# A change to a kernel

A Trainium2 kernel in Tile for eight cores. Each change is traced through the code before it is run; then its result is given, and at the end why.

## The inputs

The reference program's inputs, by name, type and shape, before any split over the cores:

~~~text
L0_attn_hidden_states: bfloat16 [2, 512, 512]
L0_attn_in_proj_w: bfloat16 [18560, 512]
L0_attn_conv_w: bfloat16 [10240, 1, 4]
L0_attn_conv_b: bfloat16 [10240]
L0_attn_dt_bias: bfloat16 [128]
L0_attn_A_log: bfloat16 [128]
L0_attn_D: bfloat16 [128]
L0_attn_norm_weight: bfloat16 [8192]
L0_attn_out_proj_w: bfloat16 [512, 8192]
L0_ffn_W_base: bfloat16 [512, 512]
L0_ffn_b_base: bfloat16 [512]
L0_ffn_W_router: bfloat16 [8, 512]
L0_ffn_A: bfloat16 [8, 16, 512]
L0_ffn_B: bfloat16 [8, 512, 16]
~~~

## The kernel

This version passes the check below.

~~~python
from concourse import mybir
import concourse.bass as bass
F32 = mybir.dt.float32
BF = mybir.dt.bfloat16
ALU = mybir.AluOpType
ACT = mybir.ActivationFunctionType
AX = mybir.AxisListType
CORES = ("core_a", "core_b", "hbm")
GROUPS = [list(range(8))]
NB, L, D = 2, 512, 512
NT = 8
EPS = 1e-5
PE_PAIRS = (0,)
NA = 6
def input_shard_spec():
    return {
        "L0_attn_out_proj_w": (None, CORES),
        "L0_attn_dt_bias": (CORES,),
        "L0_attn_A_log": (CORES,),
        "L0_attn_D": (CORES,),
        "L0_attn_norm_weight": (CORES,),
    }
def kernel(tc, ins, outs):
    nc = tc.nc
    out = outs[0]
    x_d = ins["L0_attn_hidden_states"]
    w_d = ins["L0_attn_in_proj_w"]
    cw_d = ins["L0_attn_conv_w"]
    cb_d = ins["L0_attn_conv_b"]
    wo_d = ins["L0_attn_out_proj_w"]
    pid = nc.partition_id()
    import contextlib
    with contextlib.ExitStack() as st:
        cst = st.enter_context(tc.tile_pool(name="cst", bufs=1))
        w1 = st.enter_context(tc.tile_pool(name="w1", bufs=1))
        w2 = st.enter_context(tc.tile_pool(name="w2", bufs=2))
        psA = st.enter_context(tc.tile_pool(name="psA", bufs=2, space=bass.MemoryType.PSUM))
        psB = st.enter_context(tc.tile_pool(name="psB", bufs=2, space=bass.MemoryType.PSUM))
        def A_(shape=(128, 1024), dt=F32):
            return psA.tile(list(shape), dt, name="pA", tag="pA")
        psn = [0]
        def B_(shape=(128, 512), dt=F32, tag=None):
            if tag is None:
                tag = ("pB", "pT", "pB", "pO")[psn[0] % 4]
                psn[0] += 1
            return psB.tile(list(shape), dt, name=tag, tag=tag, bufs=2 if tag == "pB" else 1)
        def G_(shape=(128, 512), dt=F32):
            return B_(shape, dt, "pB")
        def T_(shape=(128, 512), dt=F32):
            return B_(shape, dt, "pT")
        def O_(shape=(128, 512), dt=F32):
            return B_(shape, dt, "pO")
        early = contextlib.ExitStack()
        stg = early.enter_context(tc.tile_pool(name="stg", bufs=3))
        ea = early.enter_context(tc.tile_pool(name="ea", bufs=1))
        ewk = early.enter_context(tc.tile_pool(name="ewk", bufs=2))
        x2d = x_d.rearrange("b l d -> (b l) d")
        xown = ea.tile([128, D], BF, name="xown")
        nc.sync.dma_start(out=xown[:], in_=x2d[bass.ds(pid * 128, 128), :])
        xc0 = ea.tile([128, 2, D], BF, name="xc0")
        for b in range(NB):
            nc.sync.dma_start(out=xc0[:, b, :], in_=x_d[b, 0:128, :])
        def wraw(src, n=4, pool=stg, tag="wraw"):
            t_ = pool.tile([128, n, 4 * D // n], BF, name="wraw", tag=tag)
            nc.sync.dma_start(out=t_[:], in_=src)
            return t_
        wbc = ea.tile([128, 2, D], BF, name="wbc")
        wdt = ea.tile([16, D], BF, name="wdt")
        nc.sync.dma_start(out=wbc[:, 0, :], in_=w_d[bass.ds(16384 + pid * 128, 128), :])
        nc.sync.dma_start(out=wbc[:, 1, :], in_=w_d[bass.ds(17408 + pid * 128, 128), :])
        wh = [wraw(w_d[bass.ds(8192 + pid * 1024, 512), :].rearrange("(t p) d -> p t d", p=128))]
        cw = cst.tile([128, 10, 4], BF, name="cw")
        cbbc = cst.tile([128, 2], BF, name="cbbc")
        cbh = cst.tile([128, 8], BF, name="cbh")
        Dt = cst.tile([128, 8], BF, name="Dt")
        small = cst.tile([128, 3, 16], BF, name="small")
        cw2 = cw_d.rearrange("c o k -> c (o k)")
        nc.sync.dma_start(out=cw[:, 0, :], in_=cw2[bass.ds(8192 + pid * 128, 128), :])
        nc.sync.dma_start(out=cw[:, 1, :], in_=cw2[bass.ds(9216 + pid * 128, 128), :])
        nc.sync.dma_start(out=wdt[:], in_=w_d[bass.ds(18432 + pid * 16, 16), :])
        nc.sync.dma_start(out=cbbc[:, 0:1], in_=cb_d[bass.ds(8192 + pid * 128, 128)].unsqueeze(1))
        nc.sync.dma_start(out=cbbc[:, 1:2], in_=cb_d[bass.ds(9216 + pid * 128, 128)].unsqueeze(1))
        nc.sync.dma_start(out=small[:, 0, :], in_=ins["L0_attn_dt_bias"][:].unsqueeze(0).to_broadcast([128, 16]))
        nc.sync.dma_start(out=small[:, 1, :], in_=ins["L0_attn_A_log"][:].unsqueeze(0).to_broadcast([128, 16]))
        nc.sync.dma_start(out=cw[:, 2:10, :], in_=cw2[bass.ds(pid * 1024, 1024), :].rearrange("(t p) k -> p t k", p=128))
        identf = ea.tile([128, 128], F32, name="identf")
        ident = cst.tile([128, 128], BF, name="ident")
        tri = ea.tile([128, 128], F32, name="tri")
        stri = ea.tile([128, 128], F32, name="stri")
        onesf = ea.tile([128, 128], F32, name="onesf")
        maskb = cst.tile([128, 128], BF, name="maskb")
        ones1 = cst.tile([1, 128], BF, name="ones1")
        onec = cst.tile([128, 1], BF, name="onec")
        mhalf = cst.tile([128, 8], F32, name="mhalf")
        nc.gpsimd.memset(onesf[:], 1.0)
        nc.gpsimd.memset(mhalf[:], -0.5)
        nc.gpsimd.affine_select(out=ident[:], in_=onesf[:], pattern=[[-1, 128]], compare_op=ALU.is_equal, fill=0.0, base=0, channel_multiplier=1)
        nc.gpsimd.affine_select(out=identf[:], in_=onesf[:], pattern=[[-1, 128]], compare_op=ALU.is_equal, fill=0.0, base=0, channel_multiplier=1)
        nc.gpsimd.affine_select(out=tri[:], in_=onesf[:], pattern=[[1, 128]], compare_op=ALU.is_ge, fill=0.0, base=0, channel_multiplier=-1)
        nc.gpsimd.affine_select(out=stri[:], in_=onesf[:], pattern=[[-1, 128]], compare_op=ALU.is_gt, fill=0.0, base=0, channel_multiplier=1)
        nc.vector.tensor_copy(out=maskb[:], in_=tri[:])
        nc.vector.memset(ones1[:], 1.0)
        nc.vector.memset(onec[:], 1.0)
        dg0 = ea.tile([128, 4, 4, 128], BF, name="dg0")
        DI = {0: 0, 1: 1}
        for p_ in PE_PAIRS:
            for j in range(2):
                DI[2 + 2 * p_ + j] = len(DI)
        dg = cst.tile([128, len(DI), 4, 128], BF, name="dg")
        def dgt(t):
            return dg[:, DI[t]] if t in DI else dg0[:, t - 6]
        def diag(t):
            for k in range(4):
                nc.vector.tensor_scalar(out=dgt(t)[:, k, :], in0=ident[:], scalar1=cw[:, t, k:k + 1], scalar2=None, op0=ALU.mult)
        xnA = cst.tile([128, 8, 512], BF, name="xnA")
        xnv = xnA[:].rearrange("p (b c) (k l) -> p b c k l", b=2, k=4)
        def xr(c, k):
            return xnv[:, :, c, k, :]
        def lnorm():
            s6 = ea.tile([128, 6], F32, name="s6")
            mv = ea.tile([128, 2], F32, name="mv")
            ve = ea.tile([128, 1], F32, name="ve")
            rs = ea.tile([128, 1], F32, name="rs")
            xn = ea.tile([128, D], BF, name="xn")
            xo = ea.tile([128, 512], BF, name="xo")
            nc.vector.bn_stats(out=s6[:], in_=xown[:])
            nc.vector.bn_aggr(out=mv[:], in_=s6[:])
            nc.vector.tensor_scalar(out=ve[:], in0=mv[:, 1:2], scalar1=EPS, scalar2=None, op0=ALU.add)
            nc.gpsimd.tensor_tensor(out=rs[:], in0=ve[:], in1=mhalf[:, 0:1], op=ALU.pow)
            nc.vector.tensor_scalar(out=xn[:], in0=xown[:], scalar1=mv[:, 0:1], scalar2=rs[:], op0=ALU.subtract, op1=ALU.mult)
            pt = B_((128, 512), BF)
            for k in range(4):
                last = nc.tensor.transpose(pt[:, k * 128:(k + 1) * 128], xn[:, k * 128:(k + 1) * 128], ident[:])
            xoi = nc.vector.tensor_copy(out=xo[:], in_=pt[:])
            with tc.collective(replica_groups=GROUPS, shared_outs=[xnA[:]], sems=1, stream="xn") as cc:
                inc = cc.remote_dma_broadcast_einops(xnA[:], xo[:], remote_sem=cc.sems[0], repeat="R p f -> S p R f")
                cc.wait_inc(cc.sems[0], inc, acquire=[xnA[:]])
            return last.ins, xoi.ins
        xn0T = ea.tile([128, 2, 4, 128], BF, name="xn0T")
        def lnorm0():
            s6 = ea.tile([128, 2, 6], F32, name="s60")
            mv = ea.tile([128, 2, 2], F32, name="mv0")
            ve = ea.tile([128, 2], F32, name="ve0")
            rs = ea.tile([128, 2], F32, name="rs0")
            xn = ea.tile([128, 2, D], BF, name="xn0")
            for b in range(NB):
                nc.vector.bn_stats(out=s6[:, b, :], in_=xc0[:, b, :])
            for b in range(NB):
                nc.vector.bn_aggr(out=mv[:, b, :], in_=s6[:, b, :])
            nc.vector.tensor_scalar(out=ve[:], in0=mv[:, :, 1], scalar1=EPS, scalar2=None, op0=ALU.add)
            nc.gpsimd.tensor_tensor(out=rs[:], in0=ve[:], in1=mhalf[:, 0:2], op=ALU.pow)
            for b in range(NB):
                nc.vector.tensor_scalar(out=xn[:, b, :], in0=xc0[:, b, :], scalar1=mv[:, b, 0:1], scalar2=rs[:, b:b + 1], op0=ALU.subtract, op1=ALU.mult)
                pt = A_((128, 512), BF)
                for k in range(4):
                    nc.tensor.transpose(pt[:, k * 128:(k + 1) * 128], xn[:, b, k * 128:(k + 1) * 128], ident[:])
                (nc.scalar.copy if b else nc.vector.tensor_copy)(xn0T[:, b].rearrange("p k l -> p (k l)"), pt[:])
        def xi(c, k):
            return xr(c, k) if c else xn0T[:, :, k, :]
        def wtrans(dst, src, n, pairs=2, ps=None, eng=None):
            for t0 in range(0, n, pairs):
                m = min(pairs, n - t0)
                pt = (ps or B_)((128, 4, m * 128), BF)
                for j in range(m):
                    for k in range(4):
                        nc.tensor.transpose(pt[:, k, j * 128:(j + 1) * 128], src[:, t0 + j, k * 128:(k + 1) * 128], ident[:])
                cp = (nc.scalar.copy if eng is nc.scalar else eng.tensor_copy if eng else nc.any.tensor_copy)(out=dst[:, :, t0 * 128:(t0 + m) * 128], in_=pt[:])
            return cp.ins
        wbcT = cst.tile([128, 4, 256], BF, name="wbcT")
        wdtT = ea.tile([128, 4, 16], BF, name="wdtT")
        whT = cst.tile([128, 4, 1024], BF, name="whT")
        wgT = cst.tile([128, 4, 1024], BF, name="wgT")
        woT = cst.tile([128, 8, 512], BF, name="woT")
        gat = [cst.tile([128, 8, 2, 256 if c in (0, 3) else 384], BF, name=f"gat{c}") for c in range(4)]
        pay = [None] * 4
        CO = 128
        BO = [128, 256, 256]
        hpbc = cst.tile([128, 2, 2, 132], BF, name="hpbc")
        nc.gpsimd.memset(hpbc[:, :, :, 0:4], 0.0)
        def bc_in(c):
            pay[c] = w2.tile([128, 2, 256 if c in (0, 3) else 384], BF, name="pay", tag="pay")
            pb = G_((128, 2, 2, 128))
            for t in range(2):
                for k in range(4):
                    nc.tensor.matmul(pb[:, t], lhsT=wbcT[:, k, t * 128:(t + 1) * 128], rhs=xi(c, k), start=(k == 0), stop=(k == 3))
            hp = hpbc
            if c > 0:
                nc.gpsimd.tensor_copy(out=hp[:, :, :, 0:4], in_=hp[:, :, :, 128:132])
            nc.vector.tensor_copy(out=hp[:, :, :, 4:132], in_=pb[:])
        bct = {}
        def bc_conv(c):
            hp = hpbc
            pcv = G_((128, 2, 2, 128))
            for t in range(2):
                for k in range(4):
                    nc.tensor.matmul(pcv[:, t], lhsT=dg[:, t, k, :], rhs=hp[:, t, :, k + 1:k + 129], start=(k == 0), stop=(k == 3))
            bT = w1.tile([128, 2, 128], BF, name="bT", tag="bT")
            cT = w1.tile([128, 2, 128], BF, name="cT", tag="cT")
            nc.scalar.activation(bT[:], pcv[:, 0], ACT.Silu, bias=cbbc[:, 0:1])
            nc.scalar.activation(cT[:], pcv[:, 1], ACT.Silu, bias=cbbc[:, 1:2])
            bct[c] = bT, cT
        def bc_out(c):
            bT, cT = bct[c]
            pg = G_((128, 2, 128))
            for b in range(2):
                nc.tensor.matmul(pg[:, b, :], lhsT=bT[:, b, :], rhs=cT[:, b, :], start=True, stop=True)
            nc.vector.tensor_tensor(out=pay[c][:, :, 0:128], in0=pg[:], in1=maskb[:].unsqueeze(1).to_broadcast([128, 2, 128]), op=ALU.mult)
            if c > 0:
                nc.gpsimd.tensor_copy(out=pay[c][:, :, CO:CO + 128], in_=cT[:])
            if c < 3:
                pt = G_((128, 2, 128), BF)
                for b in range(2):
                    nc.tensor.transpose(pt[:, b, :], bT[:, b, :], ident[:])
                nc.vector.tensor_copy(out=pay[c][:, :, BO[c]:BO[c] + 128], in_=pt[:])
            with tc.collective(replica_groups=GROUPS, shared_outs=[gat[c][:].rearrange("p r b f -> p r (b f)")], sems=1, stream=f"gat{c}") as cc:
                inc = cc.remote_dma_broadcast_einops(gat[c][:].rearrange("p r b f -> p r (b f)"), pay[c][:].rearrange("p b f -> p (b f)"), remote_sem=cc.sems[0], repeat="R p f -> S p R f")
                cc.wait_inc(cc.sems[0], inc, acquire=[gat[c][:].rearrange("p r b f -> p r (b f)")])
        hph = []
        for p_ in range(4):
            hph.append(cst.tile([128, 2, 2, 132], BF, name=f"hp{p_}"))
            nc.gpsimd.memset(hph[p_][:, :, :, 0:4], 0.0)
        hsT, sgT, hpc = [None] * 4, [None] * 4, {}
        def hs_in(c, p_):
            if hsT[c] is None:
                hsT[c] = w2.tile([128, 8, 2, 128], BF, name="hsT")
            t0 = 2 * p_
            ph = (A_ if c == 0 else G_)((128, 2, 2, 128))
            for j in range(2):
                for k in range(4):
                    nc.tensor.matmul(ph[:, j], lhsT=whT[:, k, (t0 + j) * 128:(t0 + j + 1) * 128], rhs=xi(c, k), start=(k == 0), stop=(k == 3))
            hp = hph[p_]
            if c > 0:
                nc.gpsimd.tensor_copy(out=hp[:, :, :, 0:4], in_=hp[:, :, :, 128:132])
            if c == 0 and p_ < 2:
                nc.any.tensor_copy(out=hp[:, :, :, 4:132], in_=ph[:])
            else:
                nc.scalar.copy(hp[:, :, :, 4:132], ph[:])
        def hs_conv(c, p_):
            t0 = 2 * p_
            hp = hph[p_]
            if (c == 0 and p_ > 1) or p_ in PE_PAIRS:
                pv = (A_ if c == 0 else G_)((128, 2, 2, 128))
                for j in range(2):
                    t = t0 + j
                    for k in range(4):
                        nc.tensor.matmul(pv[:, j], lhsT=dgt(2 + t)[:, k, :], rhs=hp[:, j, :, k + 1:k + 129], start=(k == 0), stop=(k == 3))
                    ai = nc.scalar.activation(hsT[c][:, t], pv[:, j], ACT.Silu, bias=cbh[:, t:t + 1])
            else:
                acc = w2.tile([128, 2, 2, 128], F32, name="acc")
                for j in range(2):
                    t = t0 + j
                    nc.vector.tensor_scalar(out=acc[:, j], in0=hp[:, j, :, 4:132], scalar1=cw[:, 2 + t, 3:4], scalar2=cbh[:, t:t + 1], op0=ALU.mult, op1=ALU.add)
                    for k in range(3):
                        nc.vector.scalar_tensor_tensor(out=acc[:, j], in0=hp[:, j, :, k + 1:k + 129], scalar=cw[:, 2 + t, k:k + 1], in1=acc[:, j], op0=ALU.mult, op1=ALU.add)
                ai = nc.scalar.activation(hsT[c][:, t0:t0 + 2], acc[:], ACT.Silu)
            return ai.ins
        def g_in(c, t0):
            if t0 == 0:
                sgT[c] = w2.tile([128, 8, 2, 128], BF, name="sgT")
            n = 2
            pgt = G_((128, n, 2, 128))
            for j in range(n):
                for k in range(4):
                    nc.tensor.matmul(pgt[:, j], lhsT=wgT[:, k, (t0 + j) * 128:(t0 + j + 1) * 128], rhs=xr(c, k), start=(k == 0), stop=(k == 3))
            return nc.scalar.activation(sgT[c][:, t0:t0 + n], pgt[:], ACT.Silu).ins
        LT = cst.tile([128, NT, 2, 2, 128], BF, name="LT")
        RB = [cst.tile([128, 2, 8, 128], BF, name=f"rb{n}") for n in range(2)]
        mks = []
        for k in range(2):
            mk = ea.tile([128, 128], BF, name=f"mk{k}")
            nc.gpsimd.affine_select(out=mk[:], in_=onesf[:], pattern=[[1, 128]], compare_op=ALU.is_gt, fill=0.0, base=64 - 64 * k, channel_multiplier=-1)
            mks.append(mk)
        dl0 = ea.tile([128, 8], F32, name="dl0")
        delta = ea.tile([128, 8], BF, name="delta")
        nc.gpsimd.affine_select(out=dl0[:], in_=onesf[:, 0:8], pattern=[[-3, 8]], compare_op=ALU.is_ge, fill=0.0, base=-24, channel_multiplier=1)
        nc.gpsimd.affine_select(out=delta[:], in_=dl0[:], pattern=[[3, 8]], compare_op=ALU.is_ge, fill=0.0, base=26, channel_multiplier=-1)
        dmask = ea.tile([128, 8], BF, name="dmask")
        nc.gpsimd.affine_select(out=dl0[:], in_=onesf[:, 0:8], pattern=[[-3, 8]], compare_op=ALU.is_ge, fill=0.0, base=0, channel_multiplier=1)
        nc.gpsimd.affine_select(out=dmask[:], in_=dl0[:], pattern=[[3, 8]], compare_op=ALU.is_ge, fill=0.0, base=2, channel_multiplier=-1)
        negi = ea.tile([128, 64], BF, name="negi")
        nc.gpsimd.affine_select(out=negi[:], in_=onesf[:, 0:64], pattern=[[-1, 64]], compare_op=ALU.is_equal, fill=0.0, base=-64, channel_multiplier=1)
        nc.gpsimd.tensor_scalar(out=negi[64:128, :], in0=negi[64:128, :], scalar1=-1.0e30, scalar2=None, op0=ALU.mult)
        def seg_consts():
            for k in range(2):
                nc.vector.tensor_copy(out=LT[64:128, :, :, k, :].rearrange("p c r s -> p (c r) s"), in_=mks[k][64:128, :].unsqueeze(1).to_broadcast([64, 2 * NT, 128]))
            for n in range(2):
                for r in range(2):
                    nc.gpsimd.tensor_copy(out=RB[n][0:64, r], in_=delta[0:64, :].unsqueeze(2).to_broadcast([64, 8, 128]))
                    nc.gpsimd.tensor_copy(out=RB[n][64:128, r].rearrange("p h (k l) -> p (h k) l", k=2), in_=negi[64:128, :].unsqueeze(1).to_broadcast([64, 16, 64]))
        expA = ea.tile([128, 16], F32, name="expA")
        lastT, xoi = lnorm()
        lnorm0()
        with tc.issue_after(xoi):
            diag(0)
            diag(1)
        wbci = wtrans(wbcT, wbc, 2, eng=nc.scalar)
        pt = B_((128, 4, 16), BF)
        for k in range(4):
            nc.tensor.transpose(pt[:, k, :], wdt[:, k * 128:(k + 1) * 128], ident[0:16, 0:16])
        nc.vector.tensor_copy(out=wdtT[:], in_=pt[:])
        junk = ea.tile([1, 8], BF, name="junk")
        jd = nc.sync.dma_start(out=junk[:], in_=xnA[0:1, :, 0])
        with tc.issue_after(jd.ins):
            wh.append(wraw(w_d[bass.ds(8192 + pid * 1024 + 512, 512), :].rearrange("(t p) d -> p t d", p=128)))
            nc.sync.dma_start(out=cbh[:], in_=cb_d[bass.ds(pid * 1024, 1024)].rearrange("(t p) -> p t", p=128))
            for hf in range(2):
                nc.sync.dma_start(out=Dt[hf * 64:(hf + 1) * 64, :], in_=ins["L0_attn_D"].rearrange("(t two) -> two t", two=2)[hf].unsqueeze(0).to_broadcast([64, 8]))
            wg = [wraw(w_d[bass.ds(pid * 1024 + q * 512, 512), :].rearrange("(t p) d -> p t d", p=128)) for q in range(2)]
            woall = cst.tile([128, 4, 1024], BF, name="woall")
            for q in range(2):
                nc.sync.dma_start(out=woall[:, 2 * q:2 * q + 2, :], in_=wo_d[q * 256:(q + 1) * 256, :].rearrange("(t p) c -> p t c", p=128))
            wb = wraw(ins["L0_ffn_W_base"].rearrange("(t p) d -> p t d", p=128), 4, cst, "wbr")
            nw = cst.tile([128, 8], BF, name="nw")
            nc.sync.dma_start(out=nw[:], in_=ins["L0_attn_norm_weight"][:].rearrange("(t p) -> p t", p=128))
            wa = cst.tile([128, D], BF, name="wa")
            nc.sync.dma_start(out=wa[:], in_=ins["L0_ffn_A"].rearrange("e r d -> (e r) d"))
            wrb = cst.tile([40, D], BF, name="wrb")
            bbc, wr = wrb[0:1], wrb[32:40]
            nc.sync.dma_start(out=wr, in_=ins["L0_ffn_W_router"][:, :])
            nc.sync.dma_start(out=bbc, in_=ins["L0_ffn_b_base"][:].unsqueeze(0))
            wB = cst.tile([128, 4, 8, 16], BF, name="wB")
            for e in range(8):
                nc.sync.dma_start(out=wB[:, :, e, :], in_=ins["L0_ffn_B"][e].rearrange("(t p) r -> p t r", p=128))
            xres = [cst.tile([96, D], BF, name="xresA"), cst.tile([32, D], BF, name="xresB")]
            xs = x_d.rearrange("b (m r) d -> b m r d", r=8)
            for q, (m0, m1) in enumerate(((0, 48), (48, 64))):
                for b in range(NB):
                    m = m1 - m0
                    nc.sync.dma_start(out=xres[q][b * m:(b + 1) * m, :].unsqueeze(1), in_=xs[b, m0:m1, bass.ds(pid, 1), :])
        with tc.issue_after(wbci):
            nc.scalar.activation(expA[:], small[:, 1, :], ACT.Exp)
            spj = ea.tile([128, 1], F32, name="spj")
            nc.scalar.activation(spj[:], expA[:, 0:1], ACT.Softplus)
        with tc.issue_after(xoi):
            seg_consts()
            for t in (2, 3):
                diag(t)
        with tc.issue_after(lastT):
            wtrans(whT[:, :, 0:512], wh[0], 4, eng=nc.scalar)
        bc_in(0)
        hs_in(0, 0)
        pdt = B_((128, NT, 16))
        for i in range(NT):
            for k in range(4):
                mmdt = nc.tensor.matmul(pdt[:, i, :], lhsT=xnv[:, i % 2, i // 2, k, :], rhs=wdtT[:, k, :], start=(k == 0), stop=(k == 3))
        dtr = ea.tile([128, NT, 16], F32, name="dtr")
        nc.vector.tensor_tensor(out=dtr[:], in0=pdt[:], in1=small[:, 0, :].unsqueeze(1).to_broadcast([128, NT, 16]), op=ALU.add)
        wst = cst.tile([128, NT, 16], F32, name="wst")
        dts = wst
        nc.scalar.activation(dts[:], dtr[:], ACT.Softplus)
        dtc = ea.tile([128, NT, 16], F32, name="dtc")
        nc.vector.tensor_scalar(out=dtc[:], in0=dts[:], scalar1=1e-19, scalar2=None, op0=ALU.max)
        lnd = ea.tile([128, NT, 16], F32, name="lnd")
        lndi = nc.scalar.activation(lnd[:], dtc[:], ACT.Ln)
        dtA = ea.tile([128, NT, 16], F32, name="dtA")
        nc.vector.scalar_tensor_tensor(out=dtA[:], in0=dts[:], scalar=-1.0, in1=expA[:].unsqueeze(1).to_broadcast([128, NT, 16]), op0=ALU.mult, op1=ALU.mult)
        dtai = nc.vector.tensor_scalar(out=dtA[:], in0=dtA[:], scalar1=-110.0, scalar2=None, op0=ALU.max)
        hs_in(0, 1)
        dtAf = dtA[:].rearrange("p c h -> p (c h)")
        pc = B_((128, 3, 128))
        nc.tensor.matmul(pc[:, 0, :], lhsT=tri[:], rhs=dtAf, start=True, stop=True)
        nc.tensor.matmul(pc[:, 1, :], lhsT=stri[:], rhs=dtAf, start=True, stop=True)
        mmpc = nc.tensor.matmul(pc[:, 2, :], lhsT=onesf[:], rhs=dtAf, start=True, stop=True)
        with tc.issue_after(lndi.ins):
            bc_conv(0)
        with tc.issue_after(mmpc.ins):
            wtrans(whT[:, :, 512:1024], wh[1], 4, eng=nc.vector)
        with tc.issue_after(dtai.ins):
            for t in range(6, 10):
                diag(t)
        hs_in(0, 2)
        hs_in(0, 3)
        ex = cst.tile([128, 3, NT, 16], F32, name="ex")
        nc.vector.tensor_copy(out=ex[:].rearrange("p t c h -> p (t c h)"), in_=pc[:].rearrange("p t m -> p (t m)"))
        acs = ex[:, 0]
        dec = ex[:, 2]
        dramp = st.enter_context(tc.tile_pool(name="dramp", bufs=1, space=bass.MemoryType.DRAM))
        sdod = dramp.tile([128, 128], BF, name="sdod")
        def sdo_out():
            sdob = w1.tile([128, 128], BF, name="sdob", tag="bT")
            sdot = w1.tile([128, 128], BF, name="sdot", tag="cT")
            nc.gpsimd.tensor_copy(out=sdob[:], in_=ex[:, 0].rearrange("p c h -> p (c h)"))
            pt = B_((128, 128), BF)
            nc.tensor.transpose(pt[:], sdob[:], ident[:])
            nc.vector.tensor_copy(out=sdot[:], in_=pt[:])
            nc.sync.dma_start(out=sdod[:], in_=sdot[:])
        with tc.issue_after(lndi.ins):
            bc_out(0)
            for p_ in (0, 2, 3):
                hsi = hs_conv(0, p_)
        vv = ea.tile([128, NT, 16], F32, name="vv")
        nc.vector.tensor_tensor(out=vv[:], in0=lnd[:], in1=acs, op=ALU.subtract)
        TL = ea.tile([128, NT, 2, 64], BF, name="TL")
        TR = ea.tile([128, NT, 2, 8, 3], BF, name="TR")
        nc.gpsimd.memset(TL[:], 0.0)
        nc.gpsimd.memset(TL[:, :, :, 0:24], 1.0)
        for (eng, T, src) in ((nc.vector, TL[:, :, :, 24:48].rearrange("p c r (h j) -> p c r h j", j=3), vv[:]), (nc.gpsimd, TR[:], acs)):
            v4 = src.rearrange("p c (r h) -> p c r h", r=2)
            r1 = ewk.tile([128, NT, 2, 8], F32, name="r1")
            r2 = ewk.tile([128, NT, 2, 8], F32, name="r2")
            eng.tensor_copy(out=T[:, :, :, :, 0], in_=v4)
            eng.tensor_tensor(out=r1[:], in0=v4, in1=T[:, :, :, :, 0], op=ALU.subtract)
            eng.tensor_copy(out=T[:, :, :, :, 1], in_=r1[:])
            eng.tensor_tensor(out=r2[:], in0=r1[:], in1=T[:, :, :, :, 1], op=ALU.subtract)
            eng.tensor_copy(out=T[:, :, :, :, 2], in_=r2[:])
        TRt = cst.tile([24, NT, 2, 128], BF, name="TRt")
        def ltr(i0, i1):
            n = i1 - i0
            pt = T_((64, n, 2, 128), BF)
            for i in range(n):
                for r in range(2):
                    nc.tensor.transpose(pt[:, i, r, :], TL[:, i0 + i, r, :], ident[:])
            nc.vector.tensor_copy(out=LT[0:64, i0:i1, :, 0, :], in_=pt[:])
            (nc.scalar.copy if i0 else nc.vector.tensor_copy)(LT[0:64, i0:i1, :, 1, :], pt[:])
            pt = O_((24, n, 2, 128), BF)
            for i in range(n):
                for r in range(2):
                    nc.tensor.transpose(pt[:, i, r, :], TR[:, i0 + i, r].rearrange("p h j -> p (h j)"), ident[:])
            nc.vector.tensor_copy(out=TRt[:, i0:i1], in_=pt[:])
        def rbload(i):
            rb = RB[i % 2]
            for h in range(8):
                nc.sync.dma_start(out=rb[3 * h:3 * h + 3, :, h, :], in_=TRt[3 * h:3 * h + 3, i, :, :])
        ltr(0, 2)
        for i in range(2):
            for r in range(2):
                (nc.gpsimd if i + r else nc.vector).tensor_tensor(out=RB[i][0:24, r], in0=TRt[:, i, r, :].unsqueeze(1).to_broadcast([24, 8, 128]), in1=dmask[0:24, :].unsqueeze(2).to_broadcast([24, 8, 128]), op=ALU.mult)
        with tc.issue_after(lndi.ins):
            hsj = hs_conv(0, 1)
        for i0 in (2, 4, 6):
            ltr(i0, i0 + 2)
        for q in range(2):
            wtrans(wgT[:, :, q * 512:(q + 1) * 512], wg[q], 4, ps=G_, eng=nc.vector)
        dD = cst.tile([128, 8, 128], BF, name="dD")
        for t in range(8):
            nc.gpsimd.tensor_scalar(out=dD[:, t, :], in0=ident[:], scalar1=Dt[:, t:t + 1], scalar2=None, op0=ALU.mult)
        d16f = cst.tile([128, 16], F32, name="d16f")
        nc.vector.tensor_reduce(out=d16f[:], in_=identf[:].rearrange("p (j h) -> p h j", h=16), axis=AX.X, op=ALU.add)
        sel = cst.tile([128, 176], BF, name="sel")
        iota8 = cst.tile([128, 8], mybir.dt.uint32, name="iota8")
        wbT = cst.tile([128, 4, 512], BF, name="wbT")
        waT = cst.tile([128, 4, 136], BF, name="waT")
        wBT = cst.tile([128, 512], BF, name="wBT")
        xresT = [cst.tile([128, 4, 96], BF, name="xresTA"), cst.tile([128, 4, 32], BF, name="xresTB")]
        def ffn_c0():
            nc.gpsimd.memset(sel[:], 0.0)
            nc.gpsimd.tensor_copy(out=sel[:, 80:96], in_=d16f[:])
            nc.gpsimd.iota(iota8[:], pattern=[[1, 8]], base=0, channel_multiplier=0, allow_small_or_imprecise_dtypes=True)
        def ffn_cen(w_, n_, p0=0):
            s6 = wk.tile([128, 6], F32, name="s6w")
            mvw = wk.tile([128, 2], F32, name="mvw")
            nc.vector.bn_stats(out=s6[p0:p0 + n_], in_=w_)
            nc.vector.bn_aggr(out=mvw[p0:p0 + n_], in_=s6[p0:p0 + n_])
            nc.vector.tensor_scalar(out=w_, in0=w_, scalar1=mvw[p0:p0 + n_, 0:1], scalar2=None, op0=ALU.subtract)
        def ffn_w0(h):
            for t in (2 * h, 2 * h + 1):
                ffn_cen(wb[:, t, :], 128)
            wtrans(wbT[:, :, h * 256:(h + 1) * 256], wb[:, 2 * h:2 * h + 2, :], 2, ps=G_, eng=nc.vector)
        def ffn_w1():
            ffn_cen(wa[:], 128)
            ffn_cen(wr, 8, 32)
            pt = G_((128, 4, 136), BF)
            for k in range(4):
                nc.tensor.transpose(pt[:, k, 0:128], wa[:, k * 128:(k + 1) * 128], ident[:])
                nc.tensor.transpose(pt[:, k, 128:136], wr[:, k * 128:(k + 1) * 128], ident[32:40, 32:40])
            nc.vector.tensor_copy(out=waT[:], in_=pt[:])
        def ffn_w2():
            for q, n in ((0, 96), (1, 32)):
                pt = G_((128, 4, n), BF)
                for k in range(4):
                    nc.tensor.transpose(pt[:, k, :], xres[q][:, k * 128:(k + 1) * 128], ident[0:n, 0:n])
                nc.vector.tensor_copy(out=xresT[q][:], in_=pt[:])
            pt = G_((128, 512), BF)
            for t in range(4):
                nc.tensor.transpose(pt[:, t * 128:(t + 1) * 128], wB[:, t].rearrange("p e r -> p (e r)"), ident[:])
            nc.vector.tensor_copy(out=wBT[:], in_=pt[:])
        early.close()
        wk = st.enter_context(tc.tile_pool(name="wk", bufs=2, reuse_waits="tile"))
        l1 = st.enter_context(tc.tile_pool(name="l1", bufs=1, reuse_waits="tile"))
        nwf = cst.tile([128, 8], F32, name="nwf")
        nc.gpsimd.tensor_copy(out=nwf[:], in_=nw[:])
        def wo_t(t):
            pt = O_((128, 512), BF)
            for q in range(4):
                nc.tensor.transpose(pt[:, q * 128:(q + 1) * 128], woall[:, q, t * 128:(t + 1) * 128], ident[:])
            if t % 2:
                nc.vector.tensor_scalar(out=woT[:, t, :], in0=pt[:], scalar1=nw[:, t:t + 1], scalar2=None, op0=ALU.mult)
            else:
                nc.scalar.mul(woT[:, t, :], pt[:], nwf[:, t:t + 1])
        recv = [l1.tile([128, 6, 512], BF, name="recvA"), l1.tile([128, 2, 512], BF, name="recvB")]
        prev = [None, None]
        U = [dict() for _ in range(NT + 1)]
        def seg(i, r):
            c, b = divmod(i, 2)
            rb = RB[i % 2]
            if r == 0:
                U[i]["M"] = wk.tile([128, 16, 128], BF, name="M")
            M = U[i]["M"]
            pd = A_((128, 2, 512))
            for k in range(2):
                nc.tensor.matmul(pd[:, k, :].rearrange("p (h l) -> p h l", h=8), lhsT=LT[:, i, r, k, :], rhs=rb[:, r, :, k * 64:(k + 1) * 64], start=True, stop=True)
            Lm = wk.tile([128, 8, 128], BF, name="Lm")
            ei = nc.scalar.activation(Lm[:].rearrange("p h (k l) -> p k h l", k=2), pd[:].rearrange("p k (h l) -> p k h l", h=8), ACT.Exp)
            U[i]["Mi"] = nc.vector.tensor_tensor(out=M[:, r * 8:(r + 1) * 8, :], in0=Lm[:], in1=gat[c][:, :, b, 0:128], op=ALU.mult).ins
            return ei.ins
        def hstok(i):
            c, b = divmod(i, 2)
            pT = T_((128, 8, 128), BF)
            for t in range(8):
                nc.tensor.transpose(pT[:, t, :], hsT[c][:, t, b, :], ident[:])
            hs = wk.tile([128, 1024], BF, name="hs")
            nc.any.tensor_copy(out=hs[:], in_=pT[:].rearrange("p t c -> p (t c)"))
            U[i]["hs"] = hs
            if i:
                xweight(i)
        def xweight(i):
            c, b = divmod(i, 2)
            hs = U[i]["hs"]
            if c < 3:
                xw = l1.tile([128, 1024], BF, name="xw", tag="xw")
                nc.gpsimd.tensor_tensor(out=xw[:].rearrange("p (g r q) -> p g r q", g=8, r=2), in0=hs[:].rearrange("p (r g q) -> p g r q", r=2, g=8), in1=wst[:, i, :].rearrange("p (r g) -> p g r", r=2).unsqueeze(3).to_broadcast([128, 8, 2, 64]), op=ALU.mult)
                U[i]["xw"] = xw
        def cscale(i):
            c, b = divmod(i, 2)
            if c == 0:
                return
            cs = wk.tile([128, 2, 8, 128], BF, name="cs")
            nc.sync.dma_start(out=cs[:].rearrange("p r g l -> p (r g l)"), in_=sdod[i * 16:(i + 1) * 16, :].rearrange("h l -> (h l)").unsqueeze(0).to_broadcast([128, 2048]))
            for r in range(2):
                (nc.gpsimd if r == 0 else nc.vector).tensor_tensor(out=cs[:, r], in0=gat[c][:, :, b, CO:CO + 128], in1=cs[:, r], op=ALU.mult)
            U[i]["cs"] = cs
        def ydiag(i):
            c, b = divmod(i, 2)
            hs, M = U[i]["hs"], U[i]["M"]
            py = A_((128, 8, 128))
            for h in range(16):
                o = (h % 2) * 64
                nc.tensor.matmul(py[o:o + 64, h // 2, :], lhsT=hs[:, h * 64:(h + 1) * 64], rhs=M[:, h, :], start=(h % 8 < 2), stop=False, skip_group_check=True)
            if c > 0:
                cs = U[i]["cs"]
                for h in range(16):
                    o = (h % 2) * 64
                    r, g = divmod(h, 8)
                    nc.tensor.matmul(py[o:o + 64, h // 2, :], lhsT=prev[b][:, g * 128 + r * 64:g * 128 + r * 64 + 64], rhs=cs[:, r, g, :], start=False, stop=False, skip_group_check=True)
            for t in range(8):
                nc.tensor.matmul(py[:, t, :], lhsT=dD[:, t, :], rhs=hsT[c][:, t, b, :], start=False, stop=(t % 4 == 3), skip_group_check=True)
            xg = wk.tile([128, 8, 128], BF, name="xg")
            U[i]["xgi"] = nc.vector.tensor_tensor(out=xg[:].rearrange("p t (s a) -> p t a s", a=16), in0=py[:].rearrange("p t (a s) -> p t a s", s=8), in1=sgT[c][:, :, b, :].rearrange("p t (a s) -> p t a s", s=8), op=ALU.mult).ins
            U[i]["xg"] = xg
            sq = l1.tile([128, 8, 128], BF, name="sq", tag="xw" if i == 7 else "sq")
            if i == 7:
                nc.vector.tensor_tensor(out=sq[:], in0=xg[:], in1=xg[:], op=ALU.mult)
            else:
                nc.scalar.square(sq[:], xg[:])
            U[i]["sq"] = sq
        def states(i):
            c, b = divmod(i, 2)
            if c == 3:
                return
            xw = U[i]["xw"]
            pss = A_()
            for g in range(8):
                nc.tensor.matmul(pss[:, g * 128:(g + 1) * 128], lhsT=gat[c][:, g, b, BO[c]:BO[c] + 128], rhs=xw[:, g * 128:(g + 1) * 128], start=True, stop=True)
            if c == 0:
                prev[b] = l1.tile([128, 1024], BF, name=f"prev{b}")
                nc.any.tensor_copy(out=prev[b][:], in_=pss[:])
            else:
                pv = prev[b][:].rearrange("p (g r q) -> p g r q", g=8, r=2)
                nc.gpsimd.tensor_tensor(out=pv, in0=pv, in1=dec[:, i, :].rearrange("p (r g) -> p g r", r=2).unsqueeze(3).to_broadcast([128, 8, 2, 64]), op=ALU.mult)
                nc.vector.tensor_tensor(out=prev[b][:], in0=pss[:], in1=prev[b][:], op=ALU.add)
        def outp(i):
            q, uu = (0, i) if i < NA else (1, i - NA)
            xg, sq = U[i]["xg"], U[i]["sq"]
            pq = (T_ if i > 5 else O_)((128, 512))
            pout = G_((128, 512)) if i == 6 else None
            def proj():
                for t in range(8):
                    lm = nc.tensor.matmul(pout[:], lhsT=xg[:, t, :], rhs=woT[:, t, :], start=(t == 0), stop=(t == 7))
                return lm
            if i == 6:
                lm = proj()
            for t in range(8):
                nc.tensor.matmul(pq[:, 0:1], lhsT=sq[:, t, :], rhs=onec[:], start=(t == 0), stop=(t == 7))
            vr = wk.tile([128, 1], F32, name="vr")
            nc.vector.tensor_scalar(out=vr[:], in0=pq[:, 0:1], scalar1=1.0 / 1024, scalar2=EPS, op0=ALU.mult, op1=ALU.add)
            rr = wk.tile([128, 1], F32, name="rr")
            nc.gpsimd.tensor_tensor(out=rr[:], in0=vr[:], in1=mhalf[:, 0:1], op=ALU.pow)
            if i != 6:
                pout = O_((128, 512))
                lm = proj()
            part = wk.tile([128, 512], BF, name="part")
            U[i]["last"] = (lm.ins, nc.scalar.mul(part[:], pout[:], rr[:]).ins)
            with tc.collective(replica_groups=GROUPS, shared_outs=[recv[q][:, uu, :]], sems=1, stream=f"a2a{i}") as cc:
                inc = cc.remote_dma_broadcast_einops(recv[q][:, uu, :], part[:], remote_sem=cc.sems[0], rearrange="R (S a) d -> S (R a) d", sizes={"a": 16})
                cc.wait_inc(cc.sems[0], inc, acquire=[recv[q][:, uu, :]])
        def ffn(q, nu):
            n = nu * 16
            cb = G_((128, 512))
            prT = cb[:, 0:4 * n].rearrange("p (k n) -> p k n", k=4)
            for u in range(nu):
                o = (u % 2) * (nu * 8) + (u // 2) * 16
                for k in range(4):
                    nc.tensor.matmul(prT[:, k, o:o + 16], lhsT=recv[q][:, u, k * 128:(k + 1) * 128], rhs=sel[:, 80:96], start=True, stop=True)
            x1T = l1.tile([128, 4, n], BF, name="x1T")
            nc.vector.tensor_tensor(out=x1T[:], in0=prT, in1=xresT[q][:], op=ALU.add)
            pr = (O_ if q else A_)((n, 512))[:]
            pf = (T_ if q else A_)((n, 512))[:]
            nc.tensor.matmul(pr, lhsT=ident[0:n, 0:n], rhs=xres[q][:], start=True, stop=False, skip_group_check=True)
            for u in range(nu):
                o = (u % 2) * (nu * 8) + (u // 2) * 16
                nc.tensor.matmul(pr, lhsT=sel[:, 80 - o:80 - o + n], rhs=recv[q][:, u, :], start=False, stop=False, skip_group_check=True)
            pa = (cb if q else G_((128, 512)))[:, 4 * n * q:4 * n * q + 264]
            for k in range(4):
                nc.tensor.matmul(pa[0:n, 256:264], lhsT=x1T[:, k, :], rhs=waT[:, k, 128:136], start=(k == 0), stop=(k == 3))
            for k in range(4):
                nc.tensor.matmul(pa[:, 0:n], lhsT=waT[:, k, 0:128], rhs=x1T[:, k, :], start=(k == 0), stop=(k == 3))
            s6 = l1.tile([n, 6], F32, name=f"s6f{q}")
            mv = l1.tile([n, 2], F32, name=f"mvf{q}")
            with tc.issue_after(U[8]["cmb"]) if q else contextlib.nullcontext():
                nc.vector.bn_stats(out=s6[:], in_=pr)
            nc.vector.bn_aggr(out=mv[:], in_=s6[:])
            ve = l1.tile([n, 1], F32, name=f"vef{q}")
            rs = l1.tile([n, 1], F32, name=f"rsf{q}")
            nc.vector.tensor_scalar(out=ve[:], in0=mv[:, 1:2], scalar1=EPS, scalar2=None, op0=ALU.add)
            nc.gpsimd.tensor_tensor(out=rs[:], in0=ve[:], in1=mhalf[0:n, 0:1], op=ALU.pow)
            nc.tensor.matmul(pr, lhsT=ones1[:, 0:n], rhs=bbc, start=False, stop=True, skip_group_check=True)
            yield
            lg = pa[0:n, 256:264]
            m8 = l1.tile([n, 8], F32, name=f"m8{q}")
            i8 = l1.tile([n, 8], mybir.dt.uint32, name=f"i8{q}")
            nc.vector.max(out=m8[:], in_=lg)
            nc.vector.max_index(i8[:], m8[:], lg)
            dd = l1.tile([n, 1], F32, name=f"dd{q}")
            nc.vector.tensor_tensor(out=dd[:], in0=m8[:, 1:2], in1=m8[:, 0:1], op=ALU.subtract)
            oh = l1.tile([n, 2, 8], F32, name=f"oh{q}")
            nc.vector.tensor_tensor(out=oh[:], in0=iota8[0:n, :].unsqueeze(1).to_broadcast([n, 2, 8]), in1=i8[:, 0:2].unsqueeze(2).to_broadcast([n, 2, 8]), op=ALU.is_equal)
            hT = l1.tile([128, n], F32, name=f"hT{q}")
            nc.scalar.copy(hT[:], pa[:, 0:n])
            ee = l1.tile([n, 1], F32, name=f"ee{q}")
            ei = nc.scalar.activation(ee[:], dd[:], ACT.Exp, scale=rs[:]).ins
            for k in range(4):
                with tc.issue_after(U[8]["pl"]) if q else contextlib.nullcontext():
                    nc.tensor.matmul(pf, lhsT=x1T[:, k, :], rhs=wbT[:, k, :], start=(k == 0), stop=False, skip_group_check=True)
            yield
            sc = l1.tile([n, 1], F32, name=f"sc{q}")
            nc.vector.tensor_scalar(out=sc[:], in0=ee[:], scalar1=1.0, scalar2=None, op0=ALU.add)
            w8 = l1.tile([n, 8], F32, name=f"w8{q}")
            nc.vector.scalar_tensor_tensor(out=w8[:], in0=oh[:, 1, :], scalar=ee[:], in1=oh[:, 0, :], op0=ALU.mult, op1=ALU.add)
            nc.vector.reciprocal(sc[:], sc[:])
            cmb = l1.tile([n, 8, 16], BF, name=f"cmb{q}")
            U[8 - q]["cmb"] = nc.vector.tensor_scalar(out=cmb[:], in0=w8[:].unsqueeze(2).to_broadcast([n, 8, 16]), scalar1=sc[:], scalar2=2.0, op0=ALU.mult, op1=ALU.mult).ins
            pc2 = pa[:, 128:128 + n]
            nc.tensor.matmul(pc2, lhsT=cmb[:].rearrange("p e r -> p (e r)"), rhs=ident[0:n, 0:n], start=True, stop=True)
            hwT = l1.tile([128, n], BF, name=f"hwT{q}")
            nc.vector.tensor_tensor(out=hwT[:], in0=pc2, in1=hT[:], op=ALU.mult)
            U[8 - q]["pl"] = nc.tensor.matmul(pf, lhsT=hwT[:], rhs=wBT[:], start=False, stop=True, skip_group_check=True).ins
            x1 = l1.tile([n, 512], F32, name="x1f", tag="sq")
            with tc.issue_after(ei):
                nc.scalar.copy(x1[:], pr)
            yield
            oo = l1.tile([n, 512], BF, name="oo") if q == 0 else wk.tile([128, 512], BF, name="part")[0:n]
            nc.vector.scalar_tensor_tensor(out=oo[:], in0=pf, scalar=rs[:], in1=x1[:], op0=ALU.mult, op1=ALU.add)
            oall = woall[q * 96:q * 96 + n].rearrange("p t (s d) -> p (t s) d", s=2)
            with tc.collective(replica_groups=GROUPS, shared_outs=[oall], sems=1, stream=f"out{q}") as cc:
                inc = cc.remote_dma_broadcast_einops(oall, oo[:], remote_sem=cc.sems[0], repeat="R p f -> S p R f")
                cc.wait_inc(cc.sems[0], inc, acquire=[oall])
            for b in range(NB):
                with tc.issue_after(U[8]["st%d" % b]) if q else contextlib.nullcontext():
                    U[8 - q]["st%d" % b] = (nc.scalar if b else nc.sync).dma_start(out=out[b].rearrange("(m r) d -> m (r d)", r=8)[48 * q:48 * q + n // 2, :], in_=oall[b * n // 2:(b + 1) * n // 2].rearrange("m r d -> m (r d)")).ins
        def bg(i):
            c = i // 2 + 1
            if c > 3:
                return [None] * 5
            def beh(f, *a):
                with tc.issue_after(exl):
                    return f(*a)
            if i % 2 == 0:
                return [lambda: (hs_in(c, 1), bc_in(c)),
                        lambda: (beh(hs_conv, c, 1), hs_in(c, 0), beh(bc_conv, c)),
                        lambda: (hs_in(c, 2), beh(hs_conv, c, 0), bc_out(c)),
                        lambda: (beh(hs_conv, c, 2), hs_in(c, 3))]
            return [lambda: hs_conv(c, 3), lambda: g_in(c, 0), lambda: g_in(c, 2), lambda: g_in(c, 4), lambda: g_in(c, 6)]
        hstok(0)
        with tc.issue_after(hsi), tc.issue_after(hsj):
            seg(0, 0)
            seg(0, 1)
            nc.scalar.activation(ex[:], ex[:], ACT.Exp)
            seg(1, 0)
            exl = seg(1, 1)
        nc.vector.tensor_tensor(out=wst[:], in0=ex[:, 1], in1=wst[:], op=ALU.mult)
        xweight(0)
        with tc.issue_after(exl):
            for t0 in range(0, 8, 2):
                g_in(0, t0)
        sdo_out()
        for i in range(6):
            todo = bg(i)
            done = []
            def step(n=1):
                for _ in range(n):
                    f = todo.pop(0)
                    if f:
                        done.append(f())
            rbload(i + 2)
            ydiag(i)
            if i % 2 == 0:
                if i:
                    seg(i + 1, 0)
                    exl = seg(i + 1, 1)
                step(2)
                states(i)
                cscale(i + 1)
                if i == 0:
                    with tc.issue_after(exl), tc.issue_after(U[1]["Mi"]):
                        for t in range(8):
                            wo_t(t)
                    ffn_c0()
                step()
                hstok(i + 1)
                step()
            else:
                step()
                outp(i - 1)
                step(2)
                states(i)
                cscale(i + 1)
                step(2)
                hstok(i + 1)
                with tc.issue_after(done[0]), tc.issue_after(done[-1]):
                    seg(i + 1, 0)
                    outp(i)
                    seg(i + 1, 1)
                    if i == 5:
                        seg(7, 0)
                        seg(7, 1)
                        hstok(7)
                        cscale(7)
            with tc.issue_after(U[i]["xgi"]):
                if i in (1, 2):
                    ffn_w0(i - 1)
                elif i == 3:
                    ffn_w1()
                elif i == 4:
                    ffn_w2()
        ydiag(6)
        ydiag(7)
        outp(6)
        outp(7)
        f0, f1 = ffn(0, NA), ffn(1, NT - NA)
        for f, last in ((f0, False), (f0, False), (f0, False), (f1, True), (f1, True), (f0, False), (f1, True), (f1, True)):
            with tc.issue_after(U[7]["last"][0]), tc.issue_after(U[7]["last"][last]):
                next(f, None)
~~~

## The check

Each version is built for the chip and then run in the instruction-level simulator with its race detector on. The run must end, and the outputs must be finite and agree with the reference within bounds. A version can fail by a data race, a semaphore race, a deadlock, NaN or inf, wrong values, a read of memory that it has not written, or a refusal by the build. The simulator fills memory that was never written with NaN and refuses most reads of bytes that still belong to an earlier tile. Tile gives a tile its slot at its first write; tiles of one tag take their slots in the order in which the code first writes them, while other ready work may be reordered; a deadlock over slots is found when the kernel is built.

## Change 1, to the kernel above

~~~diff
--- before.py
+++ after.py
@@ -366,8 +366,8 @@
         with tc.issue_after(mmpc.ins):
             wtrans(whT[:, :, 512:1024], wh[1], 4, eng=nc.vector)
         with tc.issue_after(dtai.ins):
-            for t in range(6, 10):
-                diag(t)
+            diag(6)
+            diag(7)
         hs_in(0, 2)
         hs_in(0, 3)
         ex = cst.tile([128, 3, NT, 16], F32, name="ex")
@@ -389,7 +389,10 @@
             for p_ in (0, 2, 3):
                 hsi = hs_conv(0, p_)
         vv = ea.tile([128, NT, 16], F32, name="vv")
-        nc.vector.tensor_tensor(out=vv[:], in0=lnd[:], in1=acs, op=ALU.subtract)
+        vvi = nc.vector.tensor_tensor(out=vv[:], in0=lnd[:], in1=acs, op=ALU.subtract)
+        with tc.issue_after(vvi.ins):
+            diag(8)
+            diag(9)
         TL = ea.tile([128, NT, 2, 64], BF, name="TL")
         TR = ea.tile([128, NT, 2, 8, 3], BF, name="TR")
         nc.gpsimd.memset(TL[:], 0.0)
@@ -424,7 +427,7 @@
         ltr(0, 2)
         for i in range(2):
             for r in range(2):
-                (nc.gpsimd if i + r else nc.vector).tensor_tensor(out=RB[i][0:24, r], in0=TRt[:, i, r, :].unsqueeze(1).to_broadcast([24, 8, 128]), in1=dmask[0:24, :].unsqueeze(2).to_broadcast([24, 8, 128]), op=ALU.mult)
+                rbi = (nc.gpsimd if i + r else nc.vector).tensor_tensor(out=RB[i][0:24, r], in0=TRt[:, i, r, :].unsqueeze(1).to_broadcast([24, 8, 128]), in1=dmask[0:24, :].unsqueeze(2).to_broadcast([24, 8, 128]), op=ALU.mult)
         with tc.issue_after(lndi.ins):
             hsj = hs_conv(0, 1)
         for i0 in (2, 4, 6):
@@ -432,8 +435,9 @@
         for q in range(2):
             wtrans(wgT[:, :, q * 512:(q + 1) * 512], wg[q], 4, ps=G_, eng=nc.vector)
         dD = cst.tile([128, 8, 128], BF, name="dD")
-        for t in range(8):
-            nc.gpsimd.tensor_scalar(out=dD[:, t, :], in0=ident[:], scalar1=Dt[:, t:t + 1], scalar2=None, op0=ALU.mult)
+        with tc.issue_after(rbi.ins):
+            for t in range(8):
+                nc.gpsimd.tensor_scalar(out=dD[:, t, :], in0=ident[:], scalar1=Dt[:, t:t + 1], scalar2=None, op0=ALU.mult)
         d16f = cst.tile([128, 16], F32, name="d16f")
         nc.vector.tensor_reduce(out=d16f[:], in_=identf[:].rearrange("p (j h) -> p h j", h=16), axis=AX.X, op=ALU.add)
         sel = cst.tile([128, 176], BF, name="sel")
@@ -692,7 +696,8 @@
         with tc.issue_after(exl):
             for t0 in range(0, 8, 2):
                 g_in(0, t0)
-        sdo_out()
+        with tc.issue_after(U[1]["Mi"]):
+            sdo_out()
         for i in range(6):
             todo = bg(i)
             done = []
~~~

### Trace

1. The diff, hunk by hunk.
 - Hunk 1: inside `with tc.issue_after(dtai.ins):` the loop `for t in range(6, 10): diag(t)` becomes `diag(6)` and `diag(7)`. It touches `dg0` (pool `ea`, shape [128, 4, 4, 128], bf16), read through `dgt`.
 - Hunk 2: after `vv`, the handle `vvi` is kept, and `diag(8)` and `diag(9)` are traced under `tc.issue_after(vvi.ins)`. Same tile `dg0`, VectorE.
 - Hunk 3: the result of the masked copy into `RB[i][0:24, r]` is kept as `rbi`. No instruction changes.
 - Hunk 4: the eight `dD` writes on GpSimd go under `tc.issue_after(rbi.ins)`.
 - Hunk 5: `sdo_out()` goes under `tc.issue_after(U[1]["Mi"])`. It touches tags `bT` and `cT` of `w1`, one PSUM tile from `B_`, and the DRAM tile `sdod`.
 No pool, tag, shape or collective semaphore is added.

2. Which slots of `dg0` do the diagonal calls write? `DI = {0: 0, 1: 1}`, then with `PE_PAIRS = (0,)` the loop `DI[2 + 2 * p_ + j] = len(DI)` gives `DI[2]` and `DI[3]`. The right side is evaluated before the insert, so the values are 2 and 3. For t = 6, 7, 8, 9 the test `t in DI` fails, and `dgt(t)` returns `dg0[:, t - 6]`, that is slots 0, 1, 2, 3. `diag(t)` writes four [128, 128] blocks, k = 0..3, of its slot. After hunk 1 the early block therefore fills slots 0 and 1 of `dg0` only. Slots 2 and 3 wait for hunk 2.

3. Who reads `dg0`? `hs_conv` has the branch `if (c == 0 and p_ > 1) or p_ in PE_PAIRS:` with `lhsT=dgt(2 + t)[:, k, :]` and `t = t0 + j`, `t0 = 2 * p_`.
 - `hs_conv(0, 0)`: p_ in `PE_PAIRS`, t = 0, 1, `dgt(2)` and `dgt(3)`, which are in `dg`, written by `for t in (2, 3): diag(t)`.
 - `hs_conv(0, 2)`: t = 4, 5, `dgt(6)` and `dgt(7)`, slots 0 and 1 of `dg0`.
 - `hs_conv(0, 3)`: t = 6, 7, `dgt(8)` and `dgt(9)`, slots 2 and 3 of `dg0`.
 - `hs_conv(0, 1)`: the VectorE branch, no diagonal.
 - For c = 1..3 only p_ = 0 takes the matmul branch, with `dg`. So `dg0` slots 2 and 3 have one reader: `hs_conv(0, 3)`.

4. Question: is `hs_conv(0, 3)` traced after `diag(8)` and `diag(9)`? The code reads, in order:
 `with tc.issue_after(lndi.ins): bc_out(0)`, then `for p_ in (0, 2, 3): hsi = hs_conv(0, p_)`, then `vv = ea.tile(...)`, then `vvi = nc.vector.tensor_tensor(...)`, then the new `diag(8)`, `diag(9)`. The loop's third trip, p_ = 3, is complete before `vvi` exists. Before the change all four diagonals were traced under `dtai`, ahead of `hs_in(0, 2)`, so the read followed its write. Now the read precedes the write in program order.

5. Could the scheduler still run `diag(8)` first, since VectorE is free to go ahead? Dependencies are derived from accesses in the order traced. At the matmul of p_ = 3, j = 0, k = 0, the operand `dg0[:, 2, 0, :]` has no earlier writer, so no read-after-write wait exists. When `diag(8)` is traced, its write to the same bytes comes after that read and takes a write-after-read dependency on it. The write is held behind the matmul. The order is thus fixed the wrong way round on every schedule, and there is no race, since the two accesses are ordered.

6. Do the bytes of slots 2 and 3 hold anything at that time? `dg0` is a `bufs=1` tile of `ea`, with a slot from its first write, `diag(6)`. That call fills slot 0 and `diag(7)` slot 1. No memset or other instruction writes `dg0`; the only writer is `diag`. `ea` is opened before `wk` and `l1`, which come after `early.close()`, so no printed earlier tile had these bytes. They are therefore never written, and the simulator holds NaN there. The first matmul of `pv[:, 0]` for p_ = 3 takes `dg0[:, 2, 0, :]` as its stationary operand.

7. What would follow if execution went on? TensorE would accumulate NaN into `pv[:, 0]` and `pv[:, 1]`, and the `Silu` activation would store it in `hsT[0][:, 6]` and `hsT[0][:, 7]`. `hstok(0)` and `hstok(1)` transpose those blocks and `ydiag` uses them, so the outputs would not be finite. The NaN is the consequence; the earlier event is the read of bytes that nothing has written.

8. Does hunk 2 close a cycle? `diag(8)` waits for `vvi` and for the matmuls of `hs_conv(0, 3)`. Those need `hph[3]`, filled by `hs_in(0, 3)`, and a PSUM slot from `A_`. `vvi` needs `lnd` and `acs`, the latter from `pc`. None of these needs `diag(8)`, exactly because the read has lost its dependency on it. No deadlock appears here.

9. Hunks 3 and 4. The last `rbi` is i = 1, r = 1, where `i + r` is 2, so it is a GpSimd instruction, and the `dD` writes are on GpSimd too. `rbi` needs `TRt` from `ltr(0, 2)` and `dmask`; neither needs `dD`. The reader of `dD` is `ydiag`, traced much later. This closes.

10. Hunk 5. `U[1]["Mi"]` is set by `seg(1, 0)` and again by `seg(1, 1)`, both traced before `sdo_out()`, so the name exists. It is a VectorE instruction, and the edge reaches only instructions on that engine: the `sdot` copy. `Mi` needs `Lm` and `gat[0]`, not `sdod`. The `bT` and `cT` slots are released by `bc_out(0)`, traced earlier. `sdod` is first read in `cscale(2)`, since `cscale(1)` returns at `if c == 0`. That read follows `sdo_out` in program order and keeps its dependency on the DMA. This closes.

11. Weighing. Hunks 3 to 5 only delay instructions behind earlier ones. Hunks 1 and 2 together put the write of `dg0` slots 2 and 3 after their only reader, `hs_conv(0, 3)`, certain on every schedule. The forecast is a failure by a read of never-written memory at the first stationary operand of that convolution, with NaN as its visible trace should the run go on.

Verdict before the run: it reads memory that it has not written, or goes out of bounds (chance of passing: 3 in 100).

### Result

The version read memory that it had not written, or went out of bounds.

~~~text
concourse.bass_interp.WorkerFailure: Worker process crashed during simulation: 1 (exit code 1), 2 (exit code 1), 3 (exit code 1), 4 (exit code 1), 5 (exit code 1), 6 (exit code 1), 7 (exit code 1), 8 (exit code 1)
Worker 1 raised RuntimeError: Attempt to read data for sbuf tensor dg0_167 (id: 25) accessed memory that's uninitialized
(The other workers' errors are in this exception's `raised`, and on stderr.)
~~~

## Trying a fix

Steps 4 and 6 hold: dg0_167 (id 25) is the tile `dg0`, whose slots 2 and 3 `hs_conv(0, 3)` reads before `diag(8)` and `diag(9)` are traced. Worker 1's error is quoted; all eight crashed. Moving `vv` up keeps the diagonals behind `vvi`.

~~~diff
--- before.py
+++ after.py
@@ -385,8 +385,4 @@
             nc.vector.tensor_copy(out=sdot[:], in_=pt[:])
             nc.sync.dma_start(out=sdod[:], in_=sdot[:])
-        with tc.issue_after(lndi.ins):
-            bc_out(0)
-            for p_ in (0, 2, 3):
-                hsi = hs_conv(0, p_)
         vv = ea.tile([128, NT, 16], F32, name="vv")
         vvi = nc.vector.tensor_tensor(out=vv[:], in0=lnd[:], in1=acs, op=ALU.subtract)
@@ -394,4 +390,8 @@
             diag(8)
             diag(9)
+        with tc.issue_after(lndi.ins):
+            bc_out(0)
+            for p_ in (0, 2, 3):
+                hsi = hs_conv(0, p_)
         TL = ea.tile([128, NT, 2, 64], BF, name="TL")
         TR = ea.tile([128, NT, 2, 8, 3], BF, name="TR")
~~~

All four slots of `dg0` are now written in program order before `hs_conv(0, 2)` and `hs_conv(0, 3)` read them, so those reads wait. `vvi` needs only `lnd` and `acs`, both traced earlier, and neither needs these convolutions, so no cycle closes. No tile, byte or semaphore is added. The remaining risk is a second fault in the delayed `dD` writes or `sdo_out()`, whose edges all point backwards. Chance of passing: 93 in 100.

The patched version passed the check.

The run confirms that tracing the `diag(8)` and `diag(9)` calls before `hs_conv(0, 3)` cures the fault; the patched version was not run on a chip. All five hunks' aims remain, though no run tested one alone. The patch gives up tracing `bc_out(0)` and the convolutions of pairs 0 and 2 ahead of `vv`, although neither needs slots 2 and 3. Moving only `hs_conv(0, 3)` below the diagonals is another place to mend, untried.

## Why change 1 failed

The deciding rule is that Tile derives dependencies from the access history in the order traced. A read traced before its writer has nothing to wait for, and `issue_after` adds order only for the instructions in its block. Before the change, the loop under `dtai` was traced ahead of every `hs_conv` call and protected these reads.

A chip would be harmed as well (not run): by the code's order the convolution of head tiles 6 and 7 would take whatever bytes lay in those slots as weights.

The trace in hindsight. The forecast was right. Step 4 decided it, with the slot numbers of steps 2 and 3, and step 5 ruled out a lucky schedule. The result bears out step 6: the run stopped at a read of unwritten bytes, so the NaN path of step 7 was not reached. The patched version shows that no cycle arises even when `hs_conv(0, 3)` does depend on `diag(8)`, a case that step 8 did not have to judge. It also keeps the edges of steps 9 and 10, and it passed with them.

To carry over. When writes are moved later in the code, list every reader of the exact slots and check that each is still traced after the write, since Tile cannot wait for a writer that it has not yet seen.
